# A change to a kernel

A Trainium2 kernel in Tile for eight cores. Each change is traced through the code before it is run; then its result is given, and at the end why.

## The inputs

From the reference program:

~~~python
kernel_name = 'mk_adaln_d1_jaxref_r8_e18a4b'
~~~

The reference program's inputs, by name, type and shape, before any split over the cores:

~~~text
L0_attn_x: bfloat16 [2, 1024, 256]
L0_attn_Wq: bfloat16 [256, 256]
L0_attn_Wk: bfloat16 [256, 256]
L0_attn_Wv: bfloat16 [256, 256]
L0_attn_Wg1: bfloat16 [256, 16]
L0_attn_Wg2: bfloat16 [16, 256]
L0_attn_bg2: bfloat16 [256]
L0_attn_Wgate: bfloat16 [256, 256]
L0_attn_norm_w: bfloat16 [16]
L0_attn_Wo: bfloat16 [256, 256]
L0_ffn_gate_w: bfloat16 [8, 256]
L0_ffn_expert_fc1: bfloat16 [8, 176, 256]
L0_ffn_expert_fc2: bfloat16 [8, 176, 256]
L0_ffn_expert_proj: bfloat16 [8, 256, 176]
L0_ffn_shared_fc1: bfloat16 [704, 256]
L0_ffn_shared_fc2: bfloat16 [704, 256]
L0_ffn_shared_proj: bfloat16 [256, 704]
L0_ffn_shared_gate_w: bfloat16 [1, 256]
L0_c: bfloat16 [2, 256]
L0_wmod: bfloat16 [256, 1536]
~~~

## The kernel

This version passes the check below. Parts that the changes do not touch are left out, as marked.

~~~python
import numpy as np
from concourse import bass, mybir
AF = mybir.ActivationFunctionType
ALU = mybir.AluOpType
AX = mybir.AxisListType
BF = mybir.dt.bfloat16
F32 = mybir.dt.float32
GROUPS = [list(range(8))]
EPS = 1e-5
C_ID = 0
C_U = 128
C_X0 = 256
C_X1 = 264
C_SU = 272
C_S1 = 400
C_BK = 528
C_RP = 656
C_CM = 784
C_ME = 848
C_N = 850
SEL_N = 17 * 128
def _tables():
# ... lines 23 to 49 left out
def input_shard_spec():
    e = ("core_a", "core_b", "hbm")
    return {
        "L0_attn_x": ("core_a", ("core_b", "hbm"), None),
        "L0_c": ("core_a", None),
        "L0_ffn_expert_fc1": (e, None, None),
        "L0_ffn_expert_fc2": (e, None, None),
        "L0_ffn_expert_proj": (e, None, None),
    }
def kernel(tc, ins, outs):
# ... lines 60 to 63 left out
    ctab_d = nc.inline_tensor(ctab.astype(ml_dtypes.bfloat16), name="ctab")
    sel_d = nc.inline_tensor(sel.astype(ml_dtypes.bfloat16), name="seltab")
    V, S, T, G = nc.vector, nc.scalar, nc.tensor, nc.gpsimd
    ET = mybir.EngineType
    with tc.sbuf_pool(name="sb", bufs=1) as sb, tc.psum_pool(name="ps", bufs=6) as pp, \
            tc.psum_pool(name="pso", bufs=1) as po, tc.sbuf_pool(name="wk", bufs=4) as wk, \
            tc.manual_schedule(engines={ET.PE, ET.Activation, ET.DVE, ET.Pool, ET.SP}):
        def ps(shape, name, dt=F32):
            return pp.tile(shape, dt, name=name, tag="ps")
        def sbt(shape, name, dt=BF):
            return sb.tile(shape, dt, name=name)
        mine = [sbt([128, 768], f"mine{i}") for i in range(2)]
        W = [sbt([128, 8, 768], f"W{i}") for i in range(2)]
        st = sbt([128, 66], "st", F32)
        ST = sbt([128, 8, 66], "ST", F32)
        yt = [sbt([128, 256], "y0"), sbt([128, 128], "y1a"), sbt([128, 128], "y1b")]
        YT = [sbt([128, 8, 256], f"Y{t}") for t in range(2)]
        with tc.collective(replica_groups=GROUPS, shared_outs=[W[0][:], W[1][:], ST[:], YT[0][:], YT[1][:]], sems=6) as cc:
            S.preload_act_table_set("natural_log_exp_and_others")
            D = nc.sync
# ... lines 84 to 97 left out
            bg2 = sbt([1, 256], "bg2")
            D.dma_start(out=bg2[:], in_=ins["L0_attn_bg2"][:].unsqueeze(0))
            def wload(key, name):
                t = sbt([128, 2, 256], name)
                D.dma_start(out=t[:], in_=ins[key].rearrange("(k p) n -> p k n", p=128))
                return t
            wk_ = wload("L0_attn_Wk", "wk_")
            fA = sbt([128, 2, 256], "fA")
            fB = sbt([128, 2, 256], "fB")
            pAB = sbt([128, 2, 256], "pAB")
            e1, e2 = ins["L0_ffn_expert_fc1"][0], ins["L0_ffn_expert_fc2"][0]
            D.dma_start(out=fA[:, 0, :], in_=e1[0:128, :])
            D.dma_start(out=fA[:, 1, :], in_=e2[0:128, :])
            D.dma_start(out=pAB[:, :, 0:176], in_=ins["L0_ffn_expert_proj"][0].rearrange("(k p) f -> p k f", p=128))
            wv = wload("L0_attn_Wv", "wv")
            D.dma_start(out=ct[:, 272:C_N], in_=ctab_d[:, 272:C_N])
            D.dma_start(out=wm[:, :, 512:1536], in_=wmd[:, :, 512:1536])
            wq = wload("L0_attn_Wq", "wq")
            wgate = wload("L0_attn_Wgate", "wgate")
            D.dma_start(out=fB[0:48, 0, :], in_=e1[128:176, :])
            D.dma_start(out=fB[0:48, 1, :], in_=e2[128:176, :])
            gw = sbt([9, 256], "gw")
            D.dma_start(out=gw[0:8, :], in_=ins["L0_ffn_gate_w"][:, :])
            D.dma_start(out=gw[8:9, :], in_=ins["L0_ffn_shared_gate_w"][:, :])
            nw = sbt([16, 1], "nw")
            D.dma_start(out=nw[:], in_=ins["L0_attn_norm_w"][:].unsqueeze(1))
            wo = wload("L0_attn_Wo", "wo")
# ... lines 125 to 156 left out
            PD = po.tile([128, 512], F32, name="PD", tag="O0")
            def dummy(n, N=512, to=None):
                to = ps([128, 512], "PE") if to is None else to
                for _ in range(n):
                    T.matmul(to[:, 0:N], dm[:, 0:128], dm[:, 0:N], start=True, stop=True)
            dummy(9, to=PD)
            bs = sbt([128, 2, 6], "bs", F32)
            mv = sbt([128, 2, 2], "mv", F32)
            ce = sbt([128, 2], "ce", F32)
            S.activation(ce[:], cT[:], AF.Exp, scale=-1.0)
            for t in range(2):
                V.bn_stats(out=bs[:, t, :], in_=x[:, t, :])
# ... lines 169 to 185 left out
            G.tensor_copy(out=idf[:], in_=idn)
            def modcol(b0, name):
                m = ps([128, 4], "pm")
                for j in range(4):
                    for k in range(2):
                        T.matmul(m[:, j:j + 1], wm[:, k, b0 + 128 * j:b0 + 128 * j + 128], sT[:, k:k + 1], start=(k == 0), stop=(k == 1))
                o = sbt([128, 4], name, F32)
                V.tensor_copy(out=o[:, 0:2], in_=m[:, 0:2])
                V.tensor_scalar(out=o[:, 2:4], in0=m[:, 2:4], scalar1=1.0, scalar2=None, op0=ALU.add)
                return o
            m1 = modcol(0, "m1")
            wgp = ps([16, 2, 128], "wgp", BF)
            for k in range(2):
                T.transpose(wgp[:, k, :], wg1[:, k, :], idn)
            wg1T = sbt([16, 2, 128], "wg1T")
            S.activation(wg1T[:], wgp[:], AF.Copy, scale=-1.0)
            xT = ps([128, 2, 256], "xT", BF)
            for t in range(2):
                for k in range(2):
                    T.transpose(xT[:, k, t * 128:t * 128 + 128], xn[:, t, k * 128:k * 128 + 128], idn)
            wgf = ps([128, 2, 256], "wgf")
            for k in range(2):
                T.matmul(wgf[:, k, :], wg1T[:, k, :], wg2[:], start=True, stop=True)
            Wg = sbt([128, 2, 256], "Wg")
            nz = [ps([128, 256], f"nz{t}") for t in range(2)]
            for t in range(2):
                T.matmul(nz[t][:], nrow[:], bg2[:], start=True, stop=False)
            dummy(1, to=PD)
            hT = sbt([128, 2, 256], "hT")
            V.tensor_scalar(out=hT[:, 0, :], in0=xT[:, 0, :], scalar1=m1[:, 2:3], scalar2=m1[:, 0:1], op0=ALU.mult, op1=ALU.add)
            S.activation(hT[:, 1, :], xT[:, 1, :], AF.Identity, scale=m1[:, 3:4], bias=m1[:, 1:2])
            V.tensor_copy(out=Wg[:, 0, :], in_=wgf[:, 0, :])
            S.copy(out=Wg[:, 1, :], in_=wgf[:, 1, :])
            for t in range(2):
                for k in range(2):
                    T.matmul(nz[t][:], hT[:, k, t * 128:t * 128 + 128], Wg[:, k, :], start=False, stop=(k == 1))
            uu = sbt([128, 2, 256], "uu", F32)
            sp = sbt([128, 2, 256], "sp")
            for t in range(2):
                V.tensor_scalar(out=uu[:, t, :], in0=nz[t][:], scalar1=40.0, scalar2=None, op0=ALU.min)
            for t in range(2):
                S.activation(uu[:, t, :], uu[:, t, :], AF.Exp)
                S.activation(uu[:, t, :], uu[:, t, :], AF.Ln, bias=1.0)
            kt = ps([128, 2, 256], "kt")
            for t in range(2):
                for k in range(2):
                    T.matmul(kt[:, t, :], hT[:, k, t * 128:t * 128 + 128], wk_[:, k, :], start=(k == 0), stop=(k == 1))
            tA = ps([128, 768], "tA", BF)
            for i in range(2):
                for k in range(2):
                    T.transpose(tA[:, (2 * i + k) * 128:(2 * i + k) * 128 + 128], fA[:, i, k * 128:k * 128 + 128], idn)
            for k in range(2):
                T.transpose(tA[:, 512 + 128 * k:640 + 128 * k], pAB[:, k, 0:128], idn)
            vp = ps([128, 2, 256], "vp")
            for t in range(2):
                for k in range(2):
                    T.matmul(vp[:, t, :], hT[:, k, t * 128:t * 128 + 128], wv[:, k, :], start=(k == 0), stop=(k == 1))
            V.tensor_copy(out=mine[0][:], in_=tA[:])
            for t in range(2):
                V.tensor_tensor(out=sp[:, t, :], in0=uu[:, t, :], in1=nz[t][:], op=ALU.max)
            vt = sbt([128, 2, 256], "vt")
            S.copy(out=vt[:], in_=vp[:])
            ga_s = sbt([128, 2, 256], "ga_s", F32)
            ga_a = sbt([128, 2, 256], "ga_a", F32)
            gax = sbt([128, 2, 256], "gax", F32)
            H = ps([128, 2, 256], "H")
            T.matmul(H[:, 0, :], ct[:, C_SU:C_SU + 128], sp[:, 0, :], start=True, stop=False)
            T.matmul(H[:, 0, :], ct[:, C_S1:C_S1 + 128], sp[:, 1, :], start=False, stop=True)
            T.matmul(H[:, 1, :], ct[:, C_SU:C_SU + 128], sp[:, 1, :], start=True, stop=True)
            Mp = ps([128, 66], "Mp")
            for k in range(2):
# ... lines 257 to 259 left out
            for k in range(2):
                for t in range(2):
                    T.matmul(gt[k][:, t * 128:t * 128 + 128], sp[:, t, k * 128:k * 128 + 128], ct[:, C_U:C_U + 128], start=True, stop=True)
                for t in range(2):
                    cx = C_X0 if t == 0 else C_X1
                    T.matmul(gt[k][:, 256:264], sp[:, t, k * 128:k * 128 + 128], ct[:, cx:cx + 8], start=(t == 0), stop=(t == 1))
            kT = ps([128, 2, 256], "kT")
            for m in range(2):
                for k in range(2):
                    T.matmul(kT[:, m, :], wk_[:, k, m * 128:m * 128 + 128], hT[:, k, :], start=(k == 0), stop=(k == 1))
            eH = sbt([128, 2, 256], "eH", F32)
            Ke = sbt([128, 2, 256], "Ke")
            for t in range(2):
                S.activation(eH[:, t, :], H[:, t, :], AF.Exp)
            for t in range(2):
                V.tensor_tensor(out=Ke[:, t, :], in0=kt[:, t, :], in1=eH[:, t, :], op=ALU.mult)
            S.activation(st[:, 64:66], Mp[:, 64:66], AF.Exp)
            for k in range(2):
                for t in range(2):
                    for r in range(4):
                        c0 = k * 128 + 32 * r
                        T.matmul(Mp[32 * r:32 * r + 32, 32 * k:32 * k + 32], Ke[:, t, c0:c0 + 32], vt[:, t, c0:c0 + 32], start=(t == 0), stop=(t == 1))
            for e in range(2):
                G.tensor_copy(out=Vz[:, e].rearrange("p t (h e v) -> p (t h) e v", e=2, v=16)[:, :, e, :],
                              in_=vt[:].rearrange("p t (h e v) -> p (t h) e v", e=2, v=16)[:, :, e, :])
            eG = sbt([128, 2, 264], "eG", F32)
            eN = sbt([128, 2, 256], "eN", F32)
            Kh = sbt([128, 2, 256], "Kh")
            Qh = sbt([128, 2, 256], "Qh")
            for k in range(2):
                S.activation(eN[:, k, :], gt[k][:, 0:256], AF.Exp, scale=-1.0)
            V.tensor_tensor(out=Kh[:, 0, :], in0=kT[:, 0, :], in1=eN[:, 0, :], op=ALU.mult)
            V.tensor_tensor(out=st[:, 0:64].rearrange("p (k e v) -> p k e v", k=2, e=2), in0=Mp[:, 0:64].rearrange("p (k e v) -> p k e v", k=2, e=2),
                            in1=me[:].unsqueeze(1).unsqueeze(3).to_broadcast([128, 2, 2, 16]), op=ALU.mult)
            incS = cc.remote_dma_broadcast_einops(ST[:], st[:], remote_sem=cc.sems[1], repeat="R p f -> S p R f")
            incA = cc.remote_dma_broadcast_einops(W[0][:], mine[0][:], remote_sem=cc.sems[0], repeat="R p f -> S p R f")
            V.tensor_tensor(out=Kh[:, 1, :], in0=kT[:, 1, :], in1=eN[:, 1, :], op=ALU.mult)
            qT = ps([128, 2, 256], "qT")
            for m in range(2):
                for k in range(2):
                    T.matmul(qT[:, m, :], wq[:, k, m * 128:m * 128 + 128], hT[:, k, :], start=(k == 0), stop=(k == 1))
            for k in range(2):
                S.activation(eG[:, k, :], gt[k][:], AF.Exp)
            kp = ps([128, 2, 256], "kp", BF)
            for k in range(2):
                for t in range(2):
                    T.transpose(kp[:, t, k * 128:k * 128 + 128], Kh[:, k, t * 128:t * 128 + 128], idn)
            for k in range(2):
                V.tensor_tensor(out=Qh[:, k, :], in0=qT[:, k, :], in1=eG[:, k, 0:256], op=ALU.mult)
            Kt = sbt([128, 2, 256], "Kt")
            S.copy(out=Kt[:], in_=kp[:])
            Qe = sbt([128, 2, 2, 256], "Qe")
            V.tensor_scalar(out=Qe[:, 0], in0=Qh[:], scalar1=me[:, 0:1], scalar2=None, op0=ALU.mult)
            V.tensor_scalar(out=Qe[:, 1], in0=Qh[:], scalar1=me[:, 1:2], scalar2=None, op0=ALU.mult)
            fq = sbt([128, 3, 2, 2], "fq", F32)
            G.tensor_tensor(out=fq[:], in0=eG[:, :, 256:259].rearrange("p k c -> p c k").unsqueeze(3).to_broadcast([128, 3, 2, 2]),
                            in1=me[:].unsqueeze(1).unsqueeze(1).to_broadcast([128, 3, 2, 2]), op=ALU.mult)
            gp = ps([128, 2, 256], "gp")
            for m in range(2):
                for k in range(2):
                    T.matmul(gp[:, m, :], wgate[:, k, m * 128:m * 128 + 128], hT[:, k, :], start=(k == 0), stop=(k == 1))
            ge = sbt([128, 2, 256], "ge", F32)
            gl = sbt([128, 2, 256], "gl", F32)
            S.copy(out=gl[:], in_=gp[:])
            S.activation(ge[:], gl[:], AF.Relu, bias=c40[:])
            S.activation(ge[:], ge[:], AF.Exp, scale=-1.0, bias=c40[:])
            tB = ps([128, 768], "tB", BF)
            for i in range(2):
                for k in range(2):
                    T.transpose(tB[:, (2 * i + k) * 128:(2 * i + k) * 128 + 128], fB[:, i, k * 128:k * 128 + 128], idn)
            for k in range(2):
                T.transpose(tB[:, 512 + 128 * k:640 + 128 * k], pAB[:, k, 128:256], idn)
            KV = [ps([128, 2, 2, 32], f"KV{cp}") for cp in range(2)]
            for t in range(2):
                for k in range(2):
                    for cp in range(2):
                        if t + cp == 2:
                            continue
                        P = slice(64 * cp, 64 * cp + 64)
# ... lines 339 to 347 left out
            AT = [ps([128, 2, 2, 2, 64], f"AT{r}") for r in range(4)]
            for t in range(2):
                for cp in range(2):
                    c0 = 128 * t + 64 * cp
                    for k in range(2):
                        for r in range(4):
                            T.matmul(AT[r][64 * cp:64 * cp + 64, t, k, :, :], Kh[32 * r:32 * r + 32, k, c0:c0 + 64],
                                     Qe[32 * r:32 * r + 32, :, k, c0:c0 + 64], start=True, stop=True)
            gab = ps([128, 2, 256], "gab")
            for i, b0 in enumerate((512, 1280)):
                for k in range(2):
                    T.matmul(gab[:, i, :], sTb[:, k, :], wm[:, k, b0:b0 + 256], start=(k == 0), stop=(k == 1))
            Sr = sbt([128, 3, 2, 32], "Sr")
            G.tensor_tensor(out=Sr[:].rearrange("p c k (e v) -> p (c k e) v", v=16), in0=Ts[:].rearrange("p c k (e v) -> p (c k e) v", v=16),
                            in1=fq[:].rearrange("p c k e -> p (c k e)").unsqueeze(2).to_broadcast([128, 12, 16]), op=ALU.mult)
            cm = ct[:, C_CM:C_CM + 64]
            Am = sbt([128, 4, 8, 64], "Am")
            Ae = sbt([128, 2, 8, 64], "Ae")
            cmb = cm.unsqueeze(1).to_broadcast([128, 8, 64])
            for r in (3, 2):
                S.copy(out=Ae[:, r - 2], in_=AT[r][:].rearrange("p t k e l -> p (t k e) l"))
            G.tensor_tensor(out=Am[:, 3], in0=Ae[:, 1], in1=cmb, op=ALU.mult)
            for r in (0, 1):
                V.tensor_tensor(out=Am[:, r], in0=AT[r][:].rearrange("p t k e l -> p (t k e) l"), in1=cmb, op=ALU.mult)
            V.tensor_tensor(out=Am[:, 2], in0=Ae[:, 0], in1=cmb, op=ALU.mult)
            S.copy(out=mine[1][:], in_=tB[:])
            incB = cc.remote_dma_broadcast_einops(W[1][:], mine[1][:], remote_sem=cc.sems[2], repeat="R p f -> S p R f")
            S.activation(ge[:], ge[:], AF.Ln, bias=1.0)
            S.activation(ge[:], ge[:], AF.Exp, scale=-1.0)
            S.activation(ga_a[:], gab[:], AF.Abs, scale=2.0)
            Qg = sbt([128, 2, 256], "Qg")
            for k in range(2):
                G.tensor_tensor(out=Qg[:, k, :].rearrange("p (c t l) -> p c t l", t=2, c=2), in0=Qh[:, k, :].rearrange("p (t c l) -> p c t l", t=2, c=2),
                                in1=eG[:, k, 260:264].rearrange("p (t c) -> p c t", t=2).unsqueeze(3).to_broadcast([128, 2, 2, 64]), op=ALU.mult)
            O = [po.tile([128, 2, 128], F32, name=f"O{t}", tag=f"O{t}") for t in range(2)]
            def av(r):
                for t in range(2):
                    for k in range(2):
                        for e in range(2):
                            for cp in range(2):
                                P = slice(64 * cp, 64 * cp + 64)
                                T.matmul(O[cp][32 * r:32 * r + 32, k, 64 * t:64 * t + 64], Vz[P, e, t, k * 128 + 32 * r:k * 128 + 32 * r + 32],
                                         Am[P, r, t * 4 + k * 2 + e, :], start=(t == 0 and k == 0 and e == 0), stop=False)
# ... lines 391 to 394 left out
            for c in range(1, 4):
                t, cp = c // 2, c % 2
                for k in range(2):
                    for r in range(4):
                        R = slice(32 * r, 32 * r + 32)
                        T.matmul(O[cp][R, k, 64 * t:64 * t + 64], Sr[R, c - 1, k, :], Qh[R, k, 128 * t + 64 * cp:128 * t + 64 * cp + 64], start=False, stop=False)
            wH = sbt([128, 256], "wH")
            wHp = sbt([64, 256], "wHp")
            tHH = ps([128, 2, 256], "tHH", BF)
            tH = tHH[:, 0, :].rearrange("p (a f) -> p a f", f=64)
            for i in range(2):
                for k in range(2):
                    T.transpose(tH[:, 2 * i + k, :], fH[:, i, k * 128:k * 128 + 128], idn[0:64, 0:64])
            for k in range(2):
                T.transpose(tHH[0:64, 1, 128 * k:128 * k + 128], pH[:, k, :], idn)
            nwp = ps([128, 1], "nwp")
            T.matmul(nwp[:], ct[0:16, C_RP:C_RP + 128], nw[:], start=True, stop=True)
            gwp = ps([128, 2, 16], "gwp", BF)
            for k in range(2):
                T.transpose(gwp[:, k, 0:9], gw[:, k * 128:k * 128 + 128], idn[0:9, 0:9])
            m2 = modcol(768, "m2")
            gwT = sbt([128, 2, 9], "gwT", F32)
            V.tensor_copy(out=gwT[:], in_=gwp[:, :, 0:9])
            gwm = sbt([128, 2, 9], "gwm", F32)
            V.tensor_tensor(out=gwm[:], in0=gwT[:], in1=m2[:, 2:4].unsqueeze(2).to_broadcast([128, 2, 9]), op=ALU.mult)
            nwf = sbt([128, 1], "nwf", F32)
            V.tensor_copy(out=nwf[:], in_=nwp[:])
            dummy(2)
            cc.wait_inc(cc.sems[1], incS, acquire=[ST[:]])
            V.tensor_copy(out=Tq[:, 1:4, :], in_=ST[:, bass.ds(base, 3), :])
            for j in (2, 3):
                for k in range(2):
                    V.scalar_tensor_tensor(out=Tq[:, j, 32 * k:32 * k + 32], in0=Tq[:, j - 1, 32 * k:32 * k + 32], scalar=Tq[:, j, 64 + k:65 + k],
                                           in1=Tq[:, j, 32 * k:32 * k + 32], op0=ALU.mult, op1=ALU.add)
            S0b = sbt([128, 2, 32], "S0b")
            V.tensor_copy(out=S0b[:].rearrange("p k f -> p (k f)").unsqueeze(1), in_=Tq[:, bass.ds(quart, 1), 0:64])
            for t in range(2):
                for k in range(2):
                    for r in range(4):
                        R = slice(32 * r, 32 * r + 32)
                        T.matmul(O[t][R, k, :], S0b[R, k, :], Qg[R, k, t * 128:t * 128 + 128], start=False, stop=(k == 1))
            S.copy(out=wH[:], in_=tHH[:, 0, :])
            gs = sbt([128, 2, 256], "gs")
            V.scalar_tensor_tensor(out=gs[:], in0=gl[:], scalar=nwf[:], in1=ge[:], op0=ALU.mult, op1=ALU.mult)
            V.tensor_scalar(out=ga_s[:], in0=gab[:], scalar1=0.0, scalar2=0.5, op0=ALU.is_ge, op1=ALU.subtract)
            V.scalar_tensor_tensor(out=gax[:], in0=ga_a[:], scalar=0.5, in1=ga_s[:], op0=ALU.max, op1=ALU.mult)
            wog = sbt([128, 2, 256], "wog")
            G.tensor_tensor(out=wog[:], in0=wo[:], in1=gax[:, 0:1, :].to_broadcast([128, 2, 256]), op=ALU.mult)
            V.tensor_tensor(out=wHp[:], in0=tHH[0:64, 1, :], in1=gax[0:64, 1, :], op=ALU.mult)
            cc.wait_inc(cc.sems[0], incA, acquire=[W[0][:]])
            cc.wait_inc(cc.sems[2], incB, acquire=[W[1][:]])
            for w in range(2):
                for r0 in (0, 4):
                    G.tensor_tensor(out=W[w][:, r0:r0 + 4, 512:768], in0=W[w][:, r0:r0 + 4, 512:768],
                                    in1=gax[:, 1:2, :].to_broadcast([128, 4, 256]), op=ALU.mult)
            sq = sbt([128, 2, 2, 128], "sq")
            rr = sbt([128, 2, 2, 128], "rr", F32)
# ... lines 452 to 464 left out
            for t in range(2):
                V.tensor_tensor(out=og0[:, t].rearrange("p k (u l) -> p k u l", u=2), in0=O[t][:].rearrange("p k (u l) -> p k u l", u=2),
                                in1=gs[:].rearrange("p k (u c l) -> p c k u l", u=2, c=2)[:, t], op=ALU.mult)
            ssl = []
            for t in range(2):
                ss = ps([128, 2, 128], "ss")
                ssl.append(ss)
                for k in range(2):
                    T.matmul(ss[:, k, :], ct[:, C_BK:C_BK + 128], sq[:, t, k, :], start=True, stop=True)
            for t in range(2):
                S.activation(rr[:, t], ssl[t][:], AF.Ln, bias=eps[:])
# ... lines 476 to 484 left out
            for t in range(2):
                V.tensor_tensor(out=og[:, t], in0=og0[:, t], in1=rb[:, t], op=ALU.mult)
                At = ps([128, 256], "At")
                Atl.append(At)
                for k in range(2):
                    T.matmul(At[:], og[:, t, k, :], wog[:, k, :], start=(k == 0), stop=(k == 1))
            dummy(6)
            b2 = sbt([128, 2, 6], "b2", F32)
            def rstd2(t):
                V.bn_aggr(out=mv2[:, t, :], in_=b2[:, t, :])
                S.activation(rs2[:, t:t + 1], mv2[:, t, 1:2], AF.Ln, bias=eps[:])
                S.activation(rs2[:, t:t + 1], rs2[:, t:t + 1], AF.Exp, scale=-0.5)
            V.tensor_tensor(out=x1[:, 0, :], in0=Atl[0][:], in1=xr[:, 0, :], op=ALU.add)
            V.bn_stats(out=b2[:, 0, :], in_=x1[:, 0, :])
# ... lines 499 to 504 left out
            def post3(t):
                V.tensor_scalar(out=xb[:, t, :], in0=x1[:, t, :], scalar1=mv2[:, t, 0:1], scalar2=rs2[:, t:t + 1], op0=ALU.subtract, op1=ALU.mult)
            def post4(t):
                hp = ps([128, 2, 128], "hp", BF)
                for k in range(2):
                    T.transpose(hp[:, k, :], xb[:, t, k * 128:k * 128 + 128], idn)
                for k in range(2):
                    V.tensor_scalar(out=h2[:, k, t * 128:t * 128 + 128], in0=hp[:, k, :], scalar1=m2[:, 2 + k:3 + k], scalar2=m2[:, k:k + 1], op0=ALU.mult, op1=ALU.add)
            lg = []
            def router_mm():
                l = ps([128, 2, 16], "lg")
                lg.append(l)
                for t in range(2):
                    for k in range(2):
                        T.matmul(l[:, t, 0:9], x1T[:, t, k, :], gwc[:, k, :], start=(k == 0), stop=(k == 1))
            def router_T(t):
                hf = ps([128, 2, 128], "hf")
                for k in range(2):
                    T.transpose(hf[:, k, :], x1[:, t, k * 128:k * 128 + 128], idf[:])
                if t == 0:
                    S.copy(out=x1T[:, t], in_=hf[:])
                else:
                    V.tensor_copy(out=x1T[:, t], in_=hf[:])
            combT = sbt([9, 2, 128], "combT")
            def w2(n, name, dt=F32):
                return sbt([128, 2, n], name, dt)
            l9, m8, dd, th, tsg, den, ex, sm, mk = (w2(n, nm) for n, nm in ((9, "l9"), (8, "m8"), (8, "dd"), (8, "th"), (1, "tsg"), (8, "den"), (8, "ex"), (1, "sm"), (8, "mk")))
            cb = w2(9, "cb", BF)
            def router_a():
                V.tensor_tensor(out=l9[:], in0=lg[0][:, :, 0:9], in1=rs2[:].unsqueeze(2).to_broadcast([128, 2, 9]), op=ALU.mult)
                V.tensor_tensor(out=l9[:], in0=l9[:], in1=krow[:].unsqueeze(1).to_broadcast([128, 2, 9]), op=ALU.add)
                for t in range(2):
                    V.max(out=m8[:, t, :], in_=l9[:, t, 0:8])
                V.tensor_tensor(out=dd[:], in0=l9[:, :, 0:8], in1=m8[:, :, 0:1].to_broadcast([128, 2, 8]), op=ALU.subtract)
                S.activation(th[:], dd[:], AF.Tanh, scale=0.5)
                S.activation(tsg[:], l9[:, :, 8:9], AF.Tanh, scale=0.5)
            def router_b():
                V.tensor_scalar(out=den[:], in0=th[:], scalar1=-1.0, scalar2=1.0, op0=ALU.mult, op1=ALU.add)
                V.reciprocal(out=den[:], in_=den[:])
                V.scalar_tensor_tensor(out=ex[:], in0=th[:], scalar=1.0, in1=den[:], op0=ALU.add, op1=ALU.mult)
                V.tensor_reduce(out=sm[:], in_=ex[:], op=ALU.add, axis=AX.X)
                V.reciprocal(out=sm[:], in_=sm[:])
                V.tensor_tensor(out=mk[:], in0=l9[:, :, 0:8], in1=m8[:, :, 1:2].to_broadcast([128, 2, 8]), op=ALU.is_ge)
                V.tensor_tensor(out=mk[:], in0=mk[:], in1=ex[:], op=ALU.mult)
                V.tensor_tensor(out=cb[:, :, 0:8], in0=mk[:], in1=sm[:].to_broadcast([128, 2, 8]), op=ALU.mult)
                V.tensor_scalar(out=cb[:, :, 8:9], in0=tsg[:], scalar1=0.5, scalar2=0.5, op0=ALU.mult, op1=ALU.add)
            def router_c():
                ctp = ps([9, 2, 128], "ctp", BF)
                for t in range(2):
                    T.transpose(ctp[:, t, :], cb[:, t, :], idn)
                V.tensor_copy(out=combT[:], in_=ctp[:])
            MO = {}
            GR = [(0, 0), (0, 4), (1, 0), (1, 4)]
            def up(t, g, us):
                w, r0 = GR[g]
                hh = [ps([128, 4, 128], f"h{i}") for i in range(2)]
                for i in range(2):
                    for j in range(4):
                        for k in range(2):
                            T.matmul(hh[i][:, j, :], W[w][:, r0 + j, (2 * i + k) * 128:(2 * i + k) * 128 + 128], h2[:, k, t * 128:t * 128 + 128],
                                     start=(k == 0), stop=(k == 1))
                s = wk.tile([128, 4, 128], BF, name="s", tag="s")
                S.activation(s[:], hh[0][:], AF.Silu)
                us.append((s, hh[1]))
            def u_mul(t, g, us):
                s, h = us[g]
                u = sbt([128, 4, 128], f"u{t}{g}")
                V.tensor_tensor(out=u[:], in0=s[:], in1=h[:], op=ALU.mult)
                us[g] = u
            def uph(t, us):
                h1 = ps([64, 2, 128], "h1h")
                for i in range(2):
                    for k in range(2):
                        T.matmul(h1[:, i, :], wH[:, (2 * i + k) * 64:(2 * i + k) * 64 + 64], h2[:, k, t * 128:t * 128 + 128], start=(k == 0), stop=(k == 1))
                s = wk.tile([64, 128], BF, name="sh", tag="sh")
                S.activation(s[:], h1[:, 0, :], AF.Silu)
                u = sbt([64, 128], f"uh{t}")
                V.tensor_tensor(out=u[:], in0=s[:], in1=h1[:, 1, :], op=ALU.mult)
                us.append(u)
            def comb(t, g, us):
                w, r0 = GR[g]
                cp_ = ps([128, 4, 128], "cbp")
                for j in range(4):
                    q = 8 * w + r0 + j
                    T.matmul(cp_[:, j, :], sel_s[:, q * 128:q * 128 + 128], combT[:, t, :], start=True, stop=True)
                cs = wk.tile([128, 4, 128], BF, name="cs", tag="cs")
                S.copy(out=cs[:], in_=cp_[:])
                V.tensor_tensor(out=us[g][:], in0=us[g][:], in1=cs[:], op=ALU.mult)
            def combh(t, us):
                cp_ = ps([64, 128], "cbh")
                T.matmul(cp_[:], sel_s[:, 16 * 128:16 * 128 + 64], combT[:, t, :], start=True, stop=True)
                V.tensor_tensor(out=us[4][:], in0=us[4][:], in1=cp_[:], op=ALU.mult)
            def down(t, g, us, first=False, last=False, cols=slice(0, 256)):
                if first and t not in MO:
                    MO[t] = po.tile([128, 256], F32, name=f"MO{t}", tag=f"O{t}")
                d = slice(512 + cols.start, 512 + cols.stop)
                if g == 4:
                    T.matmul(MO[t][:, cols], us[4][:], wHp[:, cols], start=first, stop=last)
                    return
                w, r0 = GR[g]
                for j in range(4):
                    T.matmul(MO[t][:, cols], us[g][:, j, :], W[w][:, r0 + j, d], start=(first and j == 0), stop=(last and j == 3))
            od = out.rearrange("b t c -> (b t) c").rearrange("(r t u l) c -> t u l r c", t=2, u=2, l=64)
            def store(u, cols):
                for t, eng in ((0, nc.sync), (1, S)):
                    eng.dma_start(out=od[t, u, :, :, cols], in_=YT[u][64 * t:64 * t + 64, :, cols])
            incY = [0, 0]
            def fin(i, t, cols):
                y = yt[i]
                V.tensor_tensor(out=y[:], in0=MO[t][:, cols], in1=x1[:, t, cols], op=ALU.add)
                incY[t] += 0
                iy = cc.remote_dma_broadcast_einops(YT[t][:, :, cols], y[:], remote_sem=cc.sems[3 + i], repeat="R p f -> S p R f")
                return iy
# ... lines 618 to 628 left out
            router_mm()
            u_mul(0, 2, u0)
            router_a()
            up(0, 3, u0)
            u_mul(0, 3, u0)
            uph(0, u0)
            router_b()
            up(1, 0, u1)
            u_mul(1, 0, u1)
            router_c()
            comb(0, 0, u0)
            comb(0, 1, u0)
            up(1, 1, u1)
            u_mul(1, 1, u1)
            comb(0, 2, u0)
            comb(0, 3, u0)
            combh(0, u0)
            up(1, 2, u1)
            u_mul(1, 2, u1)
            down(0, 0, u0, first=True)
            down(0, 1, u0)
            down(0, 2, u0)
            down(0, 3, u0)
            down(0, 4, u0, last=True)
            A = slice(0, 256)
            i0 = fin(0, 0, A)
            up(1, 3, u1)
            u_mul(1, 3, u1)
            comb(1, 0, u1)
            comb(1, 1, u1)
            uph(1, u1)
            comb(1, 2, u1)
            comb(1, 3, u1)
            combh(1, u1)
            cc.wait_inc(cc.sems[3], i0, acquire=[YT[0][:]])
            store(0, slice(0, 256))
            ii = []
            for i, cols in ((1, slice(0, 128)), (2, slice(128, 256))):
                down(1, 0, u1, first=True, cols=cols)
                for g in range(1, 5):
                    down(1, g, u1, last=(g == 4), cols=cols)
                ii.append(fin(i, 1, cols))
            for i, cols in ((0, slice(0, 128)), (1, slice(128, 256))):
                cc.wait_inc(cc.sems[4 + i], ii[i], acquire=[YT[1][:, :, cols]])
                store(1, cols)
~~~

## The check

Each version is built for the chip and then run in the instruction-level simulator with its race detector on. The run must end, and the outputs must be finite and agree with the reference within bounds. A version can fail by a data race, a semaphore race, a deadlock, NaN or inf, wrong values, a read of memory that it has not written, or a refusal by the build. The simulator fills memory that was never written with NaN and refuses most reads of bytes that still belong to an earlier tile. Tile gives a tile its slot at its first write; tiles of one tag take their slots in the order in which the code first writes them, while other ready work may be reordered; a deadlock over slots is found when the kernel is built. The race detector takes semaphore waits and drains, with what follows from them, as order. Queue order serves between TensorE's matmuls and transposes, except in the row-tile case below; on another engine it does not order a compute instruction's write after an earlier compute instruction's read, whatever the distance. It also counts as data races, when nothing orders them, two engines on one PSUM bank and 32-partition quadrant, reads included; two matmuls from different row tiles of one tiling mode into one bank and quadrant; and two Pool instructions in which different Q7 cores both read or both write the same 16 partitions, the cores being counted from each operand's start partition. A wait on an engine's compute instruction covers its earlier compute instructions. Most reads of SBUF or PSUM bytes last written under another tensor's name are refused, padding included.

## Change 1, to the kernel above

~~~diff
--- before.py
+++ after.py
@@ -102,6 +102,11 @@
                 D.dma_start(out=t[:], in_=ins[key].rearrange("(k p) n -> p k n", p=128))
                 return t
             wk_ = wload("L0_attn_Wk", "wk_")
+            wv = wload("L0_attn_Wv", "wv")
+            D.dma_start(out=ct[:, 272:C_N], in_=ctab_d[:, 272:C_N])
+            D.dma_start(out=wm[:, :, 512:1536], in_=wmd[:, :, 512:1536])
+            wq = wload("L0_attn_Wq", "wq")
+            wgate = wload("L0_attn_Wgate", "wgate")
             fA = sbt([128, 2, 256], "fA")
             fB = sbt([128, 2, 256], "fB")
             pAB = sbt([128, 2, 256], "pAB")
@@ -109,11 +114,6 @@
             D.dma_start(out=fA[:, 0, :], in_=e1[0:128, :])
             D.dma_start(out=fA[:, 1, :], in_=e2[0:128, :])
             D.dma_start(out=pAB[:, :, 0:176], in_=ins["L0_ffn_expert_proj"][0].rearrange("(k p) f -> p k f", p=128))
-            wv = wload("L0_attn_Wv", "wv")
-            D.dma_start(out=ct[:, 272:C_N], in_=ctab_d[:, 272:C_N])
-            D.dma_start(out=wm[:, :, 512:1536], in_=wmd[:, :, 512:1536])
-            wq = wload("L0_attn_Wq", "wq")
-            wgate = wload("L0_attn_Wgate", "wgate")
             D.dma_start(out=fB[0:48, 0, :], in_=e1[128:176, :])
             D.dma_start(out=fB[0:48, 1, :], in_=e2[128:176, :])
             gw = sbt([9, 256], "gw")
@@ -159,7 +159,7 @@
                 to = ps([128, 512], "PE") if to is None else to
                 for _ in range(n):
                     T.matmul(to[:, 0:N], dm[:, 0:128], dm[:, 0:N], start=True, stop=True)
-            dummy(9, to=PD)
+            dummy(8, to=PD)
             bs = sbt([128, 2, 6], "bs", F32)
             mv = sbt([128, 2, 2], "mv", F32)
             ce = sbt([128, 2], "ce", F32)
@@ -193,20 +193,21 @@
                 V.tensor_copy(out=o[:, 0:2], in_=m[:, 0:2])
                 V.tensor_scalar(out=o[:, 2:4], in0=m[:, 2:4], scalar1=1.0, scalar2=None, op0=ALU.add)
                 return o
-            m1 = modcol(0, "m1")
             wgp = ps([16, 2, 128], "wgp", BF)
             for k in range(2):
                 T.transpose(wgp[:, k, :], wg1[:, k, :], idn)
             wg1T = sbt([16, 2, 128], "wg1T")
             S.activation(wg1T[:], wgp[:], AF.Copy, scale=-1.0)
-            xT = ps([128, 2, 256], "xT", BF)
-            for t in range(2):
-                for k in range(2):
-                    T.transpose(xT[:, k, t * 128:t * 128 + 128], xn[:, t, k * 128:k * 128 + 128], idn)
+            m1 = modcol(0, "m1")
             wgf = ps([128, 2, 256], "wgf")
             for k in range(2):
                 T.matmul(wgf[:, k, :], wg1T[:, k, :], wg2[:], start=True, stop=True)
             Wg = sbt([128, 2, 256], "Wg")
+            S.copy(out=Wg[:], in_=wgf[:])
+            xT = ps([128, 2, 256], "xT", BF)
+            for t in range(2):
+                for k in range(2):
+                    T.transpose(xT[:, k, t * 128:t * 128 + 128], xn[:, t, k * 128:k * 128 + 128], idn)
             nz = [ps([128, 256], f"nz{t}") for t in range(2)]
             for t in range(2):
                 T.matmul(nz[t][:], nrow[:], bg2[:], start=True, stop=False)
@@ -214,8 +215,6 @@
             hT = sbt([128, 2, 256], "hT")
             V.tensor_scalar(out=hT[:, 0, :], in0=xT[:, 0, :], scalar1=m1[:, 2:3], scalar2=m1[:, 0:1], op0=ALU.mult, op1=ALU.add)
             S.activation(hT[:, 1, :], xT[:, 1, :], AF.Identity, scale=m1[:, 3:4], bias=m1[:, 1:2])
-            V.tensor_copy(out=Wg[:, 0, :], in_=wgf[:, 0, :])
-            S.copy(out=Wg[:, 1, :], in_=wgf[:, 1, :])
             for t in range(2):
                 for k in range(2):
                     T.matmul(nz[t][:], hT[:, k, t * 128:t * 128 + 128], Wg[:, k, :], start=False, stop=(k == 1))
@@ -230,24 +229,24 @@
             for t in range(2):
                 for k in range(2):
                     T.matmul(kt[:, t, :], hT[:, k, t * 128:t * 128 + 128], wk_[:, k, :], start=(k == 0), stop=(k == 1))
-            tA = ps([128, 768], "tA", BF)
-            for i in range(2):
-                for k in range(2):
-                    T.transpose(tA[:, (2 * i + k) * 128:(2 * i + k) * 128 + 128], fA[:, i, k * 128:k * 128 + 128], idn)
-            for k in range(2):
-                T.transpose(tA[:, 512 + 128 * k:640 + 128 * k], pAB[:, k, 0:128], idn)
             vp = ps([128, 2, 256], "vp")
             for t in range(2):
                 for k in range(2):
                     T.matmul(vp[:, t, :], hT[:, k, t * 128:t * 128 + 128], wv[:, k, :], start=(k == 0), stop=(k == 1))
-            V.tensor_copy(out=mine[0][:], in_=tA[:])
+            gab = ps([128, 2, 256], "gab")
+            for i, b0 in enumerate((512, 1280)):
+                for k in range(2):
+                    T.matmul(gab[:, i, :], sTb[:, k, :], wm[:, k, b0:b0 + 256], start=(k == 0), stop=(k == 1))
+            dummy(1, to=PD)
             for t in range(2):
                 V.tensor_tensor(out=sp[:, t, :], in0=uu[:, t, :], in1=nz[t][:], op=ALU.max)
+            ga_s = sbt([128, 2, 256], "ga_s", F32)
+            ga_a = sbt([128, 2, 256], "ga_a", F32)
+            gab2 = sbt([128, 2, 256], "gab2", F32)
+            gax = sbt([128, 2, 256], "gax", F32)
+            S.activation(gab2[:], gab[:], AF.Copy, scale=2.0)
             vt = sbt([128, 2, 256], "vt")
             S.copy(out=vt[:], in_=vp[:])
-            ga_s = sbt([128, 2, 256], "ga_s", F32)
-            ga_a = sbt([128, 2, 256], "ga_a", F32)
-            gax = sbt([128, 2, 256], "gax", F32)
             H = ps([128, 2, 256], "H")
             T.matmul(H[:, 0, :], ct[:, C_SU:C_SU + 128], sp[:, 0, :], start=True, stop=False)
             T.matmul(H[:, 0, :], ct[:, C_S1:C_S1 + 128], sp[:, 1, :], start=False, stop=True)
@@ -267,6 +266,12 @@
             for m in range(2):
                 for k in range(2):
                     T.matmul(kT[:, m, :], wk_[:, k, m * 128:m * 128 + 128], hT[:, k, :], start=(k == 0), stop=(k == 1))
+            tA = ps([128, 768], "tA", BF)
+            for i in range(2):
+                for k in range(2):
+                    T.transpose(tA[:, (2 * i + k) * 128:(2 * i + k) * 128 + 128], fA[:, i, k * 128:k * 128 + 128], idn)
+            for k in range(2):
+                T.transpose(tA[:, 512 + 128 * k:640 + 128 * k], pAB[:, k, 0:128], idn)
             eH = sbt([128, 2, 256], "eH", F32)
             Ke = sbt([128, 2, 256], "Ke")
             for t in range(2):
@@ -279,9 +284,8 @@
                     for r in range(4):
                         c0 = k * 128 + 32 * r
                         T.matmul(Mp[32 * r:32 * r + 32, 32 * k:32 * k + 32], Ke[:, t, c0:c0 + 32], vt[:, t, c0:c0 + 32], start=(t == 0), stop=(t == 1))
-            for e in range(2):
-                G.tensor_copy(out=Vz[:, e].rearrange("p t (h e v) -> p (t h) e v", e=2, v=16)[:, :, e, :],
-                              in_=vt[:].rearrange("p t (h e v) -> p (t h) e v", e=2, v=16)[:, :, e, :])
+            G.tensor_scalar(out=ga_s[:, 0, :], in0=gab2[:, 0, :], scalar1=0.0, scalar2=0.5, op0=ALU.is_ge, op1=ALU.subtract)
+            G.tensor_scalar(out=ga_a[:, 0, :], in0=gab2[:, 0, :], scalar1=0.5, scalar2=None, op0=ALU.abs_max)
             eG = sbt([128, 2, 264], "eG", F32)
             eN = sbt([128, 2, 256], "eN", F32)
             Kh = sbt([128, 2, 256], "Kh")
@@ -294,35 +298,46 @@
             incS = cc.remote_dma_broadcast_einops(ST[:], st[:], remote_sem=cc.sems[1], repeat="R p f -> S p R f")
             incA = cc.remote_dma_broadcast_einops(W[0][:], mine[0][:], remote_sem=cc.sems[0], repeat="R p f -> S p R f")
             V.tensor_tensor(out=Kh[:, 1, :], in0=kT[:, 1, :], in1=eN[:, 1, :], op=ALU.mult)
+            gp = ps([128, 2, 256], "gp")
+            for m in range(2):
+                for k in range(2):
+                    T.matmul(gp[:, m, :], wgate[:, k, m * 128:m * 128 + 128], hT[:, k, :], start=(k == 0), stop=(k == 1))
             qT = ps([128, 2, 256], "qT")
             for m in range(2):
                 for k in range(2):
                     T.matmul(qT[:, m, :], wq[:, k, m * 128:m * 128 + 128], hT[:, k, :], start=(k == 0), stop=(k == 1))
             for k in range(2):
                 S.activation(eG[:, k, :], gt[k][:], AF.Exp)
+            S.copy(out=mine[0][:], in_=tA[:])
             kp = ps([128, 2, 256], "kp", BF)
             for k in range(2):
                 for t in range(2):
                     T.transpose(kp[:, t, k * 128:k * 128 + 128], Kh[:, k, t * 128:t * 128 + 128], idn)
             for k in range(2):
                 V.tensor_tensor(out=Qh[:, k, :], in0=qT[:, k, :], in1=eG[:, k, 0:256], op=ALU.mult)
+            ge = sbt([128, 2, 256], "ge", F32)
+            gl = sbt([128, 2, 256], "gl", F32)
+            S.copy(out=gl[:], in_=gp[:])
             Kt = sbt([128, 2, 256], "Kt")
             S.copy(out=Kt[:], in_=kp[:])
+            S.activation(ge[:], gl[:], AF.Relu, bias=c40[:])
+            S.activation(ge[:], ge[:], AF.Exp, scale=-1.0, bias=c40[:])
             Qe = sbt([128, 2, 2, 256], "Qe")
             V.tensor_scalar(out=Qe[:, 0], in0=Qh[:], scalar1=me[:, 0:1], scalar2=None, op0=ALU.mult)
             V.tensor_scalar(out=Qe[:, 1], in0=Qh[:], scalar1=me[:, 1:2], scalar2=None, op0=ALU.mult)
             fq = sbt([128, 3, 2, 2], "fq", F32)
             G.tensor_tensor(out=fq[:], in0=eG[:, :, 256:259].rearrange("p k c -> p c k").unsqueeze(3).to_broadcast([128, 3, 2, 2]),
                             in1=me[:].unsqueeze(1).unsqueeze(1).to_broadcast([128, 3, 2, 2]), op=ALU.mult)
-            gp = ps([128, 2, 256], "gp")
-            for m in range(2):
-                for k in range(2):
-                    T.matmul(gp[:, m, :], wgate[:, k, m * 128:m * 128 + 128], hT[:, k, :], start=(k == 0), stop=(k == 1))
-            ge = sbt([128, 2, 256], "ge", F32)
-            gl = sbt([128, 2, 256], "gl", F32)
-            S.copy(out=gl[:], in_=gp[:])
-            S.activation(ge[:], gl[:], AF.Relu, bias=c40[:])
-            S.activation(ge[:], ge[:], AF.Exp, scale=-1.0, bias=c40[:])
+            for e in range(2):
+                G.tensor_copy(out=Vz[:, e].rearrange("p t (h e v) -> p (t h) e v", e=2, v=16)[:, :, e, :],
+                              in_=vt[:].rearrange("p t (h e v) -> p (t h) e v", e=2, v=16)[:, :, e, :])
+            G.tensor_tensor(out=gax[:, 0, :], in0=ga_a[:, 0, :], in1=ga_s[:, 0, :], op=ALU.mult)
+            Qg = sbt([128, 2, 256], "Qg")
+            for k in range(2):
+                G.tensor_tensor(out=Qg[:, k, :].rearrange("p (c t l) -> p c t l", t=2, c=2), in0=Qh[:, k, :].rearrange("p (t c l) -> p c t l", t=2, c=2),
+                                in1=eG[:, k, 260:264].rearrange("p (t c) -> p c t", t=2).unsqueeze(3).to_broadcast([128, 2, 2, 64]), op=ALU.mult)
+            wog = sbt([128, 2, 256], "wog")
+            G.tensor_tensor(out=wog[:], in0=wo[:], in1=gax[:, 0:1, :].to_broadcast([128, 2, 256]), op=ALU.mult)
             tB = ps([128, 768], "tB", BF)
             for i in range(2):
                 for k in range(2):
@@ -353,10 +368,12 @@
                         for r in range(4):
                             T.matmul(AT[r][64 * cp:64 * cp + 64, t, k, :, :], Kh[32 * r:32 * r + 32, k, c0:c0 + 64],
                                      Qe[32 * r:32 * r + 32, :, k, c0:c0 + 64], start=True, stop=True)
-            gab = ps([128, 2, 256], "gab")
-            for i, b0 in enumerate((512, 1280)):
-                for k in range(2):
-                    T.matmul(gab[:, i, :], sTb[:, k, :], wm[:, k, b0:b0 + 256], start=(k == 0), stop=(k == 1))
+            nwp = ps([128, 1], "nwp")
+            T.matmul(nwp[:], ct[0:16, C_RP:C_RP + 128], nw[:], start=True, stop=True)
+            gwp = ps([128, 2, 16], "gwp", BF)
+            for k in range(2):
+                T.transpose(gwp[:, k, 0:9], gw[:, k * 128:k * 128 + 128], idn[0:9, 0:9])
+            dummy(2)
             Sr = sbt([128, 3, 2, 32], "Sr")
             G.tensor_tensor(out=Sr[:].rearrange("p c k (e v) -> p (c k e) v", v=16), in0=Ts[:].rearrange("p c k (e v) -> p (c k e) v", v=16),
                             in1=fq[:].rearrange("p c k e -> p (c k e)").unsqueeze(2).to_broadcast([128, 12, 16]), op=ALU.mult)
@@ -374,11 +391,6 @@
             incB = cc.remote_dma_broadcast_einops(W[1][:], mine[1][:], remote_sem=cc.sems[2], repeat="R p f -> S p R f")
             S.activation(ge[:], ge[:], AF.Ln, bias=1.0)
             S.activation(ge[:], ge[:], AF.Exp, scale=-1.0)
-            S.activation(ga_a[:], gab[:], AF.Abs, scale=2.0)
-            Qg = sbt([128, 2, 256], "Qg")
-            for k in range(2):
-                G.tensor_tensor(out=Qg[:, k, :].rearrange("p (c t l) -> p c t l", t=2, c=2), in0=Qh[:, k, :].rearrange("p (t c l) -> p c t l", t=2, c=2),
-                                in1=eG[:, k, 260:264].rearrange("p (t c) -> p c t", t=2).unsqueeze(3).to_broadcast([128, 2, 2, 64]), op=ALU.mult)
             O = [po.tile([128, 2, 128], F32, name=f"O{t}", tag=f"O{t}") for t in range(2)]
             def av(r):
                 for t in range(2):
@@ -398,29 +410,9 @@
                     for r in range(4):
                         R = slice(32 * r, 32 * r + 32)
                         T.matmul(O[cp][R, k, 64 * t:64 * t + 64], Sr[R, c - 1, k, :], Qh[R, k, 128 * t + 64 * cp:128 * t + 64 * cp + 64], start=False, stop=False)
-            wH = sbt([128, 256], "wH")
-            wHp = sbt([64, 256], "wHp")
-            tHH = ps([128, 2, 256], "tHH", BF)
-            tH = tHH[:, 0, :].rearrange("p (a f) -> p a f", f=64)
-            for i in range(2):
-                for k in range(2):
-                    T.transpose(tH[:, 2 * i + k, :], fH[:, i, k * 128:k * 128 + 128], idn[0:64, 0:64])
-            for k in range(2):
-                T.transpose(tHH[0:64, 1, 128 * k:128 * k + 128], pH[:, k, :], idn)
-            nwp = ps([128, 1], "nwp")
-            T.matmul(nwp[:], ct[0:16, C_RP:C_RP + 128], nw[:], start=True, stop=True)
-            gwp = ps([128, 2, 16], "gwp", BF)
-            for k in range(2):
-                T.transpose(gwp[:, k, 0:9], gw[:, k * 128:k * 128 + 128], idn[0:9, 0:9])
-            m2 = modcol(768, "m2")
-            gwT = sbt([128, 2, 9], "gwT", F32)
-            V.tensor_copy(out=gwT[:], in_=gwp[:, :, 0:9])
-            gwm = sbt([128, 2, 9], "gwm", F32)
-            V.tensor_tensor(out=gwm[:], in0=gwT[:], in1=m2[:, 2:4].unsqueeze(2).to_broadcast([128, 2, 9]), op=ALU.mult)
+            cc.wait_inc(cc.sems[1], incS, acquire=[ST[:]])
             nwf = sbt([128, 1], "nwf", F32)
             V.tensor_copy(out=nwf[:], in_=nwp[:])
-            dummy(2)
-            cc.wait_inc(cc.sems[1], incS, acquire=[ST[:]])
             V.tensor_copy(out=Tq[:, 1:4, :], in_=ST[:, bass.ds(base, 3), :])
             for j in (2, 3):
                 for k in range(2):
@@ -433,16 +425,13 @@
                     for r in range(4):
                         R = slice(32 * r, 32 * r + 32)
                         T.matmul(O[t][R, k, :], S0b[R, k, :], Qg[R, k, t * 128:t * 128 + 128], start=False, stop=(k == 1))
-            S.copy(out=wH[:], in_=tHH[:, 0, :])
             gs = sbt([128, 2, 256], "gs")
             V.scalar_tensor_tensor(out=gs[:], in0=gl[:], scalar=nwf[:], in1=ge[:], op0=ALU.mult, op1=ALU.mult)
-            V.tensor_scalar(out=ga_s[:], in0=gab[:], scalar1=0.0, scalar2=0.5, op0=ALU.is_ge, op1=ALU.subtract)
-            V.scalar_tensor_tensor(out=gax[:], in0=ga_a[:], scalar=0.5, in1=ga_s[:], op0=ALU.max, op1=ALU.mult)
-            wog = sbt([128, 2, 256], "wog")
-            G.tensor_tensor(out=wog[:], in0=wo[:], in1=gax[:, 0:1, :].to_broadcast([128, 2, 256]), op=ALU.mult)
-            V.tensor_tensor(out=wHp[:], in0=tHH[0:64, 1, :], in1=gax[0:64, 1, :], op=ALU.mult)
             cc.wait_inc(cc.sems[0], incA, acquire=[W[0][:]])
             cc.wait_inc(cc.sems[2], incB, acquire=[W[1][:]])
+            G.tensor_scalar(out=ga_s[:, 1, :], in0=gab2[:, 1, :], scalar1=0.0, scalar2=0.5, op0=ALU.is_ge, op1=ALU.subtract)
+            G.tensor_scalar(out=ga_a[:, 1, :], in0=gab2[:, 1, :], scalar1=0.5, scalar2=None, op0=ALU.abs_max)
+            G.tensor_tensor(out=gax[:, 1, :], in0=ga_a[:, 1, :], in1=ga_s[:, 1, :], op=ALU.mult)
             for w in range(2):
                 for r0 in (0, 4):
                     G.tensor_tensor(out=W[w][:, r0:r0 + 4, 512:768], in0=W[w][:, r0:r0 + 4, 512:768],
@@ -465,6 +454,11 @@
             for t in range(2):
                 V.tensor_tensor(out=og0[:, t].rearrange("p k (u l) -> p k u l", u=2), in0=O[t][:].rearrange("p k (u l) -> p k u l", u=2),
                                 in1=gs[:].rearrange("p k (u c l) -> p c k u l", u=2, c=2)[:, t], op=ALU.mult)
+            m2 = modcol(768, "m2")
+            gwT = sbt([128, 2, 9], "gwT", F32)
+            V.tensor_copy(out=gwT[:], in_=gwp[:, :, 0:9])
+            gwm = sbt([128, 2, 9], "gwm", F32)
+            V.tensor_tensor(out=gwm[:], in0=gwT[:], in1=m2[:, 2:4].unsqueeze(2).to_broadcast([128, 2, 9]), op=ALU.mult)
             ssl = []
             for t in range(2):
                 ss = ps([128, 2, 128], "ss")
@@ -488,7 +482,17 @@
                 Atl.append(At)
                 for k in range(2):
                     T.matmul(At[:], og[:, t, k, :], wog[:, k, :], start=(k == 0), stop=(k == 1))
-            dummy(6)
+            wH = sbt([128, 256], "wH")
+            wHp = sbt([64, 256], "wHp")
+            tHH = ps([128, 2, 256], "tHH", BF)
+            tH = tHH[:, 0, :].rearrange("p (a f) -> p a f", f=64)
+            for i in range(2):
+                for k in range(2):
+                    T.transpose(tH[:, 2 * i + k, :], fH[:, i, k * 128:k * 128 + 128], idn[0:64, 0:64])
+            for k in range(2):
+                T.transpose(tHH[0:64, 1, 128 * k:128 * k + 128], pH[:, k, :], idn)
+            S.copy(out=wH[:], in_=tHH[:, 0, :])
+            dummy(4)
             b2 = sbt([128, 2, 6], "b2", F32)
             def rstd2(t):
                 V.bn_aggr(out=mv2[:, t, :], in_=b2[:, t, :])
@@ -632,34 +636,35 @@
             up(0, 3, u0)
             u_mul(0, 3, u0)
             uph(0, u0)
+            up(1, 0, u1)
             router_b()
-            up(1, 0, u1)
             u_mul(1, 0, u1)
-            router_c()
-            comb(0, 0, u0)
-            comb(0, 1, u0)
             up(1, 1, u1)
             u_mul(1, 1, u1)
+            up(1, 2, u1)
+            router_c()
+            u_mul(1, 2, u1)
+            V.tensor_tensor(out=wHp[:], in0=tHH[0:64, 1, :], in1=gax[0:64, 1, :], op=ALU.mult)
+            comb(0, 0, u0)
+            up(1, 3, u1)
+            comb(0, 1, u0)
+            u_mul(1, 3, u1)
+            uph(1, u1)
             comb(0, 2, u0)
             comb(0, 3, u0)
             combh(0, u0)
-            up(1, 2, u1)
-            u_mul(1, 2, u1)
             down(0, 0, u0, first=True)
+            comb(1, 0, u1)
             down(0, 1, u0)
+            comb(1, 1, u1)
             down(0, 2, u0)
+            comb(1, 2, u1)
             down(0, 3, u0)
             down(0, 4, u0, last=True)
+            comb(1, 3, u1)
+            combh(1, u1)
             A = slice(0, 256)
             i0 = fin(0, 0, A)
-            up(1, 3, u1)
-            u_mul(1, 3, u1)
-            comb(1, 0, u1)
-            comb(1, 1, u1)
-            uph(1, u1)
-            comb(1, 2, u1)
-            comb(1, 3, u1)
-            combh(1, u1)
             cc.wait_inc(cc.sems[3], i0, acquire=[YT[0][:]])
             store(0, slice(0, 256))
             ii = []
@@ -668,6 +673,6 @@
                 for g in range(1, 5):
                     down(1, g, u1, last=(g == 4), cols=cols)
                 ii.append(fin(i, 1, cols))
-            for i, cols in ((0, slice(0, 128)), (1, slice(128, 256))):
-                cc.wait_inc(cc.sems[4 + i], ii[i], acquire=[YT[1][:, :, cols]])
-                store(1, cols)
+            for i in range(2):
+                cc.wait_inc(cc.sems[4 + i], ii[i], acquire=[YT[1][:]])
+            store(1, slice(0, 256))
~~~

### Trace

1. The hunks, in order.
   - The loads of `wv`, `ct[:, 272:C_N]`, `wm[:, :, 512:1536]`, `wq` and `wgate` move before those of `fA` and `pAB` on the SP queue.
   - `dummy(9, to=PD)` becomes `dummy(8, to=PD)`. PD sits in pool `po`, tag O0.
   - `modcol(0, "m1")` moves after `wg1T`. `Wg` is written by one `S.copy` before xT.
   - The tA transposes leave the place after `kt`. The `V.tensor_copy` into `mine[0]` is removed, and `gab` moves up. New are `dummy(1, to=PD)` and `gab2`.
   - tA reappears after kT.
   - Pool gets `ga_s[:, 0]` and `ga_a[:, 0]`, and the Vz copies move down.
   - After the `incS` and `incA` lines, gp moves up, `S.copy(out=mine[0][:], in_=tA[:])` is added, and `gl` and `ge` move up. Vz, `gax[:, 0]`, `Qg` and `wog` follow on Pool.
   - `nwp`, `gwp` and `dummy(2)` come after AT. The old gab, the `AF.Abs` line and the old Qg go.
   - The `wait_inc` of sems[1] comes before `nwf`. `gax[:, 1]` is made on Pool.
   - `m2`, `gwT` and `gwm` go after og0. tHH and `wH` go after At, and `dummy(6)` becomes 4.
   - The tail calls are reordered, `wHp` moves there, and the last two waits come before one store.

2. Loads. Each part of a destination tile is still written once, and each reader comes later in the code. `wm` columns 512 to 1535 serve gab (512:768, 1280:1536) and m2 (768:1280). Their load is printed ahead of all three. Nothing here opens a read before a write.

3. `Wg` and `m1`. `S.copy(out=Wg[:], in_=wgf[:])` reads 512 fp32 columns, one bank, and writes SBUF. The matmuls into wgf precede it and the nz matmuls that read Wg follow it. wg1T is written from wgp before wgf uses it. The hT lines read m1 after modcol. This hunk holds.

4. Does the early part oversubscribe the six "ps" slots? At gab the live tiles are nz0, nz1, kt, vp and gab, which is five; xT was released by the hT lines. The `sp` lines release nz0 and nz1, `gab2` releases gab, and `vt` releases vp. After that come kt, H, Mp, the two `gt` (their creation lies in the left-out lines 257 to 259), kT and tA, which makes seven. tA therefore waits for a release. The first is H, read by `S.activation(eH[:, t, :], H[:, t, :], AF.Exp)`. That line depends only on H matmuls that stand before tA on TensorE. TensorE stalls and ACT proceeds, so there is no cycle.

5. What becomes of `mine[0]`? Before the change, `V.tensor_copy(out=mine[0][:], in_=tA[:])` stood far ahead of the broadcast. The diff removes it. The lines in the new order are:
   - tA transposes, then eH and Ke, eN, `Kh[:, 0, :]`, and `st[:, 0:64]`;
   - `incS = cc.remote_dma_broadcast_einops(ST[:], st[:], ...)`;
   - `incA = cc.remote_dma_broadcast_einops(W[0][:], mine[0][:], remote_sem=cc.sems[0], ...)`, an unchanged context line;
   - `Kh[:, 1, :]`, gp, qT, eG;
   - `S.copy(out=mine[0][:], in_=tA[:])`.

   The only printed write of `mine[0]` comes after the only printed read of it.

6. Can a dependency repair that order? Tile derives read-after-write order from accesses already traced. At the `incA` line no printed write of `mine[0]` exists, so the broadcast has no producer to wait for. The later `S.copy` becomes a write after that read and is held behind it. The broadcast then takes 128 by 768 bf16 never written under the name `mine[0]`. A tile gets its slot at its first write, and here the first access is a read.

7. Could a left-out line write `mine[0]`? Lines 84 to 97 and 125 to 156 are not shown, and a clearing of `mine[0]` there cannot be excluded from print. The passing code needs none, since the removed copy covered all 768 columns (six transposes of 128). Even with such a write, W[0] on every core would receive stale contents instead of expert weights, and `up` reads W[0] for groups 0 and 1. The version would still fail, by wrong values.

8. Does `mine[1]` suffer likewise? `S.copy(out=mine[1][:], in_=tB[:])` stands directly before the `incB` line, so that one is in order. `st[:, 64:66]` and `st[:, 0:64]` are also both written before `incS`.

9. Pool operands. `gab2`, `ga_s`, `ga_a` and `gax` are all SBUF float32, so the Trainium skill's ban on GpSimd touching PSUM is respected: the PSUM read of gab is made by ACT. Arithmetic: is_ge minus 0.5 gives ±0.5, and abs_max of 2g with 0.5 gives max(|2g|, 0.5). The product equals the old gax. The new Pool work uses all 128 partitions from partition 0, so each core stays on its own 16.

10. Slots around AT. tB, AT0 to AT3, nwp, gwp and the PE tile of `dummy(2)` make eight. gwp and PE need releases, which come from `S.copy(out=Ae[:, r - 2], ...)` and the V lines on AT[0] and AT[1]. All their inputs precede gwp on TensorE, so the stall ends. nwp is freed at `nwf`; gwp is held until `gwT`. The incS wait before `nwf` depends on remote stores issued earlier, not on nwp.

11. `m2`, `gwm` and tHH. The printed readers (post4 among them) come after the new place. Lines 452 to 464 are left out, so a use there cannot be checked. tHH holds one slot until `wHp`, which follows u_mul(1, 2). Five slots serve the `up` pairs, and each pair is released by its Silu and its u_mul before the following pair needs more. `wHp` precedes `down(0, 4, ...)`.

12. Tail. `up(1, 3)` and `uph(1, u1)` still append before `combh(1, u1)` indexes us[4]. The interleaved comb matmuls write banks other than MO[0]'s, so MO[0]'s accumulation is untouched. Both sems 4 and 5 are waited on before `store(1, slice(0, 256))`, which covers both column halves.

13. Weighing. The fault of steps 5 and 6 holds on every schedule, because it is fixed by code order and the later write is itself held behind the read. It is also met long before the tail. NaN spreading through W[0] would be the symptom if the read were let through; the first thing met should be the read of unwritten `mine[0]`. The forecast is a failure as a read of never-written memory.

Verdict before the run: it reads memory that it has not written, or goes out of bounds (chance of passing: 3 in 100).

### Result

The version was refused by the build.

~~~text
AssertionError: tensor_scalar on nc.gpsimd: op0=abs_max and op1=bypass must each be one of bypass, add, subtract, mult, max, min, is_equal, is_gt, is_ge, is_le, is_lt, the Pool engine's TENSOR_SCALAR op set (neuron-cc: NCC_IXCG966 "Instruction engine check failed (Pool)"; a bit-vector op pair is a Vector-engine-only form there, NCC_IBIR766). not_equal and the bit-vector ops run on nc.vector.tensor_scalar; divide, pow, mod and abs_max on neither engine's tensor_scalar
~~~

## Trying a fix

The message refuses `op0=abs_max` with `op1=bypass` in a Pool `tensor_scalar`, and allows `abs_max` on neither engine's form. Change 1 added it for `ga_a[:, 0, :]`, and again for `ga_a[:, 1, :]`. The trace's step 9 checked memory and arithmetic, not the op set. A repair must supply max(|2g|, 0.5) from allowed ops. One ACT `Abs` of `gab2`, which already holds 2g, fills both halves; Pool then takes `max` with 0.5, so most of the moved work stays there. The refusal hid the order fault of steps 5 and 6: `incA` is traced before the only printed write of `mine[0]`. Moving the send directly behind its `S.copy` gives it a producer and keeps the tA placement that the change chose.

~~~diff
--- before.py
+++ after.py
@@ -246,4 +246,5 @@
             gax = sbt([128, 2, 256], "gax", F32)
             S.activation(gab2[:], gab[:], AF.Copy, scale=2.0)
+            S.activation(ga_a[:], gab2[:], AF.Abs)
             vt = sbt([128, 2, 256], "vt")
             S.copy(out=vt[:], in_=vp[:])
@@ -286,5 +287,5 @@
                         T.matmul(Mp[32 * r:32 * r + 32, 32 * k:32 * k + 32], Ke[:, t, c0:c0 + 32], vt[:, t, c0:c0 + 32], start=(t == 0), stop=(t == 1))
             G.tensor_scalar(out=ga_s[:, 0, :], in0=gab2[:, 0, :], scalar1=0.0, scalar2=0.5, op0=ALU.is_ge, op1=ALU.subtract)
-            G.tensor_scalar(out=ga_a[:, 0, :], in0=gab2[:, 0, :], scalar1=0.5, scalar2=None, op0=ALU.abs_max)
+            G.tensor_scalar(out=ga_a[:, 0, :], in0=ga_a[:, 0, :], scalar1=0.5, scalar2=None, op0=ALU.max)
             eG = sbt([128, 2, 264], "eG", F32)
             eN = sbt([128, 2, 256], "eN", F32)
@@ -297,5 +298,4 @@
                             in1=me[:].unsqueeze(1).unsqueeze(3).to_broadcast([128, 2, 2, 16]), op=ALU.mult)
             incS = cc.remote_dma_broadcast_einops(ST[:], st[:], remote_sem=cc.sems[1], repeat="R p f -> S p R f")
-            incA = cc.remote_dma_broadcast_einops(W[0][:], mine[0][:], remote_sem=cc.sems[0], repeat="R p f -> S p R f")
             V.tensor_tensor(out=Kh[:, 1, :], in0=kT[:, 1, :], in1=eN[:, 1, :], op=ALU.mult)
             gp = ps([128, 2, 256], "gp")
@@ -310,4 +310,5 @@
                 S.activation(eG[:, k, :], gt[k][:], AF.Exp)
             S.copy(out=mine[0][:], in_=tA[:])
+            incA = cc.remote_dma_broadcast_einops(W[0][:], mine[0][:], remote_sem=cc.sems[0], repeat="R p f -> S p R f")
             kp = ps([128, 2, 256], "kp", BF)
             for k in range(2):
@@ -431,5 +432,5 @@
             cc.wait_inc(cc.sems[2], incB, acquire=[W[1][:]])
             G.tensor_scalar(out=ga_s[:, 1, :], in0=gab2[:, 1, :], scalar1=0.0, scalar2=0.5, op0=ALU.is_ge, op1=ALU.subtract)
-            G.tensor_scalar(out=ga_a[:, 1, :], in0=gab2[:, 1, :], scalar1=0.5, scalar2=None, op0=ALU.abs_max)
+            G.tensor_scalar(out=ga_a[:, 1, :], in0=ga_a[:, 1, :], scalar1=0.5, scalar2=None, op0=ALU.max)
             G.tensor_tensor(out=gax[:, 1, :], in0=ga_a[:, 1, :], in1=ga_s[:, 1, :], op=ALU.mult)
             for w in range(2):
~~~

Both Pool lines now use an allowed op, and the product stays max(|2g|, 0.5) times a half with g's sign. The broadcast reads all 768 columns after their copy, well before `incA` is declared as awaited. No PSUM tile is added: `Abs` reads SBUF. The remaining risks are a left-out line between 452 and 464 that uses `m2` or `gwm` ahead of their new place, and slot pressure from gwp and tHH. A pass is somewhat likelier than not. Chance of passing: 66 in 100.

The patched version passed the check.

The run confirms that the patched version builds and passes, though it was not run on a chip. The patch cures the refusal for the check and gives `incA` a printed producer. No run tested the `incA` move alone, so its need rests on the code. It gives up the Pool-only form of `ga_a`, with one more ScalarE instruction, and the early place of the send; moving the `S.copy` of `mine[0]` ahead of `incA` was the other place to mend.

## Why change 1 failed

The deciding rule is the Pool engine's op set for `tensor_scalar`, and it comes from the build's message. Before the change these lines were outside its reach: ScalarE formed the magnitude with `AF.Abs` and VectorE took the maximum with `op0=ALU.max`, so Pool had no part in it. The neighbouring `ga_s` lines, also moved to Pool, use is_ge and subtract, which are in the set. The order of `incA` and the copy into `mine[0]` is a separate fault in the code, which the build did not report.

On a chip. The build refuses this version, so no program exists and nothing reaches a chip.

The trace in hindsight. Step 9 went wrong. It visited the deciding lines and closed on "abs_max of 2g with 0.5 gives max(|2g|, 0.5)", assuming that any ALU op serves on Pool's `tensor_scalar`. The printed code held a sign of risk: the passing kernel shows no abs_max in its printed lines, so the op and its engine were both new.

Steps 5 and 6 are sound as a trace of the order. What the check would have reported for it was not run, since the patched version mends both faults at once. Step 13's expectation that this fault is the first thing met is false: the build checks the ops before any simulated read.

To carry over. When a change moves arithmetic to Pool's `tensor_scalar`, check op0 and op1 against that engine's op set as well as the operand's memory and the result; abs_max is outside it, and by the message outside VectorE's `tensor_scalar` too, so moving the same line to that engine would not have helped. A build refusal precedes any fault seen in simulation.
